# A change to a kernel

A Trainium2 kernel in raw Bass. Each change is traced through the code before it is run; then its result is given, and at the end why.

## The inputs

The reference program's inputs, by name, type and shape:

~~~text
L0_attn_a_x: float32 [2, 1024, 128]
L0_attn_a_w_attn: float32 [128, 384]
L0_attn_a_w_proj: float32 [128, 128]
L0_attn_a_lambda_q1: float32 [4]
L0_attn_a_lambda_q2: float32 [4]
L0_attn_a_lambda_k1: float32 [4]
L0_attn_a_lambda_k2: float32 [4]
L0_attn_a_gamma: float32 [8]
L0_attn_b_Wq: float32 [128, 1024]
L0_attn_b_bq: float32 [1024]
L0_attn_b_Wk: float32 [128, 1024]
L0_attn_b_bk: float32 [1024]
L0_attn_b_Wv: float32 [128, 1024]
L0_attn_b_bv: float32 [1024]
L0_attn_b_Wo: float32 [1024, 128]
L0_attn_b_bo: float32 [128]
L0_ffn_W: float32 [128, 128]
L0_ffn_Wp: float32 [32, 128]
L0_ffn_bp: float32 [32]
L0_ffn_sim: float32 [32, 4]
L0_ffn_temp: float32 [1]
L0_ffn_Wd0: float32 [1, 128]
L0_ffn_Wu0: float32 [128, 1]
L0_ffn_Wd1: float32 [2, 128]
L0_ffn_Wu1: float32 [128, 2]
L0_ffn_Wd2: float32 [4, 128]
L0_ffn_Wu2: float32 [128, 4]
L0_ffn_Wd3: float32 [8, 128]
L0_ffn_Wu3: float32 [128, 8]
~~~

## The kernel

This version passes the check below. Parts that the changes do not touch are left out, as marked.

~~~python
from contextlib import ExitStack
import concourse.bass as bass
from concourse import mybir
F32 = mybir.dt.float32
BF16 = mybir.dt.bfloat16
ALU = mybir.AluOpType
ACT = mybir.ActivationFunctionType
X = mybir.AxisListType.X
P = 128
D = 128
BATCH = 2
T = 1024
NT = T // P
TILES = BATCH * NT
EPS = 1e-5
NEG = -1e30
BIG = 3e38
LAMBDA_INIT = 0.2
A_HD = 4
A_V = 8
GROUPS = 8
TERM_Q = (0, 0, 1, 0, 1, 2)
TERM_K = (0, 1, 0, 2, 1, 0)
M_ROW = len(TERM_Q) * A_HD
H = 16
C = 64
HID = H * C
JB = 4
CHUNKS = C // JB
POOL_HEADS = 5
P_RING = 4
EV_RING = 2
NORM_AT = 3
QKV_AT = (5, 6, 8)
TAKE_AT = (6, 7, 9)
MAX_AT = (8, 10, 11)
PROJ = 32
E = 4
R_PAD = 8
CLAMP_MAX = 4.605170185988092
FT = 4
class Count:
    def __init__(self, sem, per, first=0):
        self.sem, self.per, self.first, self.n = sem, per, first, 0
    def at(self, it, k):
        return it * self.per + (self.first + k)
    def next(self, it):
        self.n += 1
        return self.at(it, self.n)
    def check(self):
        assert self.n == self.per, (self.sem, self.n, self.per)
def phase_a1(nc, x_all, w, ident, rows_q, rows_k, v_nat, pw):
    S = TILES // FT
    with ExitStack() as ctx:
        sb = lambda n, s, d=F32: ctx.enter_context(nc.sbuf_tensor("a1_" + n, s, d))
        sem = lambda n, per: Count(ctx.enter_context(nc.semaphore("a1_" + n)), per)
        xn = sb("xn", [P, FT, D])
        sq = sb("sq", [P, FT, D])
        st = sb("st", [P, 4, FT])
        xnT = sb("xnT", [P, FT * P])
        res = sb("res", [P, FT * P])
        ps_t = ctx.enter_context(nc.psum_tensor("a1_ps_t", [P, FT * P], F32))
        ps = ctx.enter_context(nc.psum_tensor("a1_ps", [P, 3, FT * P], F32))
        dve_step = sem("dve_step", 19)
        rstd_ready = sem("rstd_ready", 1)
        xnT_psum = sem("xnT_psum", 1)
        xnT_ready = sem("xnT_ready", 1)
        qkv_psum = sem("qkv_psum", 3)
        block = ctx.enter_context(nc.Block())
        @block.vector
        def _(dve):
            with dve.Fori(0, S) as s:
                layernorm(nc, dve, dve_step, x_all[:, bass.ds(s * FT, FT), :], xn, sq, st, rstd_ready, s)
                for i, rows in enumerate((rows_q, rows_k)):
                    dve.wait_ge(qkv_psum.sem, qkv_psum.at(s, i + 1))
                    nc.vector.tensor_scalar(res[:], ps[:, i, :], 1.0 / A_HD if i == 0 else 1.0, None, ALU.mult).then_inc(dve_step.sem, 1)
                    dve.wait_ge(dve_step.sem, dve_step.next(s))
                    for part in range(3):
                        dst = rows[:, part, bass.ds(s * FT * P, FT * P)]
                        nc.vector.tensor_copy(dst, res[:]).then_inc(dve_step.sem, 1)
                        dve.wait_ge(dve_step.sem, dve_step.next(s))
                        if part < 2:
                            nc.vector.tensor_tensor(res[:], res[:], dst, ALU.subtract).then_inc(dve_step.sem, 1)
                            dve.wait_ge(dve_step.sem, dve_step.next(s))
                dve.wait_ge(qkv_psum.sem, qkv_psum.at(s, 3))
                nc.vector.tensor_copy(v_nat[:, bass.ds(s * FT, FT), :], ps[:, 2, :].rearrange("p (n d) -> p n d", n=FT)).then_inc(dve_step.sem, 1)
                dve.wait_ge(dve_step.sem, dve_step.next(s))
            dve_step.check()
        @block.gpsimd
        def _(pool):
            with pool.Fori(0, S) as s:
                pool.wait_ge(dve_step.sem, dve_step.at(s, 5))
                nc.gpsimd.tensor_tensor(st[:, 3, :], st[:, 2, :], pw[:, 0:FT], ALU.pow).then_inc(rstd_ready.sem, 1)
        @block.scalar
        def _(act):
            with act.Fori(0, S) as s:
                act.wait_ge(xnT_psum.sem, xnT_psum.at(s, 1))
                nc.scalar.copy(xnT[:], ps_t[:]).then_inc(xnT_ready.sem, 1)
        @block.tensor
        def _(pe):
            with pe.Fori(0, S) as s:
                pe.wait_ge(dve_step.sem, dve_step.at(s, 6))
                for n in range(FT):
                    last = nc.tensor.transpose(ps_t[:, n * P:(n + 1) * P], xn[:, n, :], ident[:])
                last.then_inc(xnT_psum.sem, 1)
                pe.wait_ge(xnT_ready.sem, xnT_ready.at(s, 1))
                for i in range(2):
                    nc.tensor.matmul(ps[:, i, :], w[:, i * D:(i + 1) * D], xnT[:], start=True, stop=True).then_inc(qkv_psum.sem, 1)
                for n in range(FT):
                    last = nc.tensor.matmul(ps[:, 2, n * P:(n + 1) * P], xnT[:, n * P:(n + 1) * P], w[:, 2 * D:3 * D],
                                            start=True, stop=True)
                last.then_inc(qkv_psum.sem, 1)
def layernorm(nc, dve, dve_step, x, xn, sq, st, rstd_ready, s):
    n = xn.shape[1]
    bc = lambda i: st[:, i, :].unsqueeze(2).broadcast_to([P, n, D])
    nc.vector.tensor_reduce(st[:, 0, :], x, X, ALU.add).then_inc(dve_step.sem, 1)
    dve.wait_ge(dve_step.sem, dve_step.next(s))
    nc.vector.scalar_tensor_tensor(xn[:], bc(0), -1.0 / D, x, ALU.mult, ALU.add).then_inc(dve_step.sem, 1)
    dve.wait_ge(dve_step.sem, dve_step.next(s))
    nc.vector.tensor_tensor(sq[:], xn[:], xn[:], ALU.mult).then_inc(dve_step.sem, 1)
    dve.wait_ge(dve_step.sem, dve_step.next(s))
    nc.vector.tensor_reduce(st[:, 1, :], sq[:], X, ALU.add).then_inc(dve_step.sem, 1)
    dve.wait_ge(dve_step.sem, dve_step.next(s))
    nc.vector.tensor_scalar(st[:, 2, :], st[:, 1, :], 1.0 / D, EPS, ALU.mult, ALU.add).then_inc(dve_step.sem, 1)
    dve.wait_ge(dve_step.sem, dve_step.next(s))
    dve.wait_ge(rstd_ready.sem, rstd_ready.at(s, 1))
    nc.vector.tensor_tensor(xn[:], xn[:], bc(3), ALU.mult).then_inc(dve_step.sem, 1)
    dve.wait_ge(dve_step.sem, dve_step.next(s))
def phase_a2(nc, rows_q, rows_k, v_nat, att, k):
    with ExitStack() as ctx:
        sb = lambda n, s, d=F32: ctx.enter_context(nc.sbuf_tensor("a2_" + n, s, d))
        sem = lambda n, per, first=0: Count(ctx.enter_context(nc.semaphore("a2_" + n)), per, first)
# ... lines 133 to 141 left out
        ps = ctx.enter_context(nc.psum_tensor("a2_ps", [P, 8, 512], F32))
# ... lines 143 to 146 left out
        units = [(t, (0, 1, 2, 3)) for t in range(4)] + [(t, hh) for t in range(4, NT) for hh in ((0, 1), (2, 3))]
        sc_psum = sem("sc_psum", len(units))
        max_done = sem("max_done", len(units))
        steps = [(sbk, hh) for sbk in range(NT) for hh in range(4)]
        st_psum = sem("st_psum", len(steps))
        exp_done = sem("exp_done", len(steps))
        av_done = sem("av_done", len(steps), 1)
        o_copied = sem("o_copied", 1)
        oT_psum = sem("oT_psum", 1)
        v1_ready = sem("v1_ready", 1)
        block = ctx.enter_context(nc.Block())
        def base(u):
            return 4 * (u % 2)
        @block.gpsimd
        def _(pool):
            nc.gpsimd.memset(mrows[:], 0.0).then_inc(ready.sem, 1)
            nc.gpsimd.memset(v1[:, :, :, A_V + 1:], 0.0)
            nc.gpsimd.memset(v1[:, :, :, 0:A_V], 0.0)
            nc.gpsimd.memset(v1[:, :, :, A_V:A_V + 1], 1.0).then_inc(ready.sem, 1)
        @block.tensor
        def _(pe):
            pe.wait_ge(ready.sem, 2)
            pe.sem_inc(av_done.sem, 1)
            with pe.Fori(0, BATCH) as b, pe.Fori(0, GROUPS) as g:
                it = b * GROUPS + g
                def spread(sel, rows, bank, stop):
                    for half in range(2):
                        for part in range(3):
                            last = nc.tensor.matmul(ps[:, bank + half, :], sel[:, part, bass.ds(g * P, P)],
                                                    rows[:, part, bass.ds(b * T + half * 512, 512)],
                                                    start=part == 0, stop=stop and part == 2)
                    return last
                pe.wait_ge(dve_step.sem, dve_step.at(it, 0))
                spread(k["sel_q"], rows_q, 0, True).then_inc(rows_psum.sem, 1)
                spread(k["sel_k"], rows_k, 2, True).then_inc(rows_psum.sem, 1)
                pe.wait_ge(rows_sb.sem, rows_sb.at(it, 2))
                for u, (t, heads) in enumerate(units):
                    if u >= 2:
                        pe.wait_ge(max_done.sem, max_done.at(it, u - 1))
                    n = (t + 1) * P
                    for i, hh in enumerate(heads):
                        r = slice(32 * hh, 32 * hh + 32)
                        bank = base(u) + i * (4 // len(heads))
                        for c in range(0, n, 512):
                            w = min(512, n - c)
                            nc.tensor.matmul(ps[:, bank + c // 512, 0:w], rq[r, t * P:(t + 1) * P], rk[r, c:c + w],
                                             start=True, stop=c + w < n)
                        c = t * P
                        last = nc.tensor.matmul(ps[:, bank + c // 512, c % 512:c % 512 + P], k["ident_b"][:], k["mask"][:],
                                                start=False, stop=True)
                    last.then_inc(sc_psum.sem, 1)
                pe.wait_ge(dve_step.sem, dve_step.at(it, 5))
# ... lines 199 to 205 left out
                LAG = 3
                def values(n):
                    sbk, hh = steps[n]
                    pe.wait_ge(exp_done.sem, exp_done.at(it, n + 1))
                    t0 = sbk * P
                    for lo, hi in ((0, 512), (512, T)):
                        lo = max(lo, t0)
                        if lo < hi:
                            last = nc.tensor.matmul(ps[32 * hh:32 * hh + 32, 6 + lo // 512, lo % 512:(hi - 1) % 512 + 1],
                                                    v1[:, sbk, hh // 2, :], ex[:, n % 4, lo - t0:hi - t0],
                                                    start=sbk == 0, stop=sbk == (3 if hi == 512 else NT - 1))
                    last.then_inc(av_done.sem, 1)
                for n, (sbk, hh) in enumerate(steps):
                    if n >= 3:
                        pe.wait_ge(exp_done.sem, exp_done.at(it, n - 2))
# ... lines 221 to 223 left out
                    for c in range(0, width, 512):
                        w = min(512, width - c)
                        last = nc.tensor.matmul(ps[:, bank + c // 512, 0:w], rk[r, sbk * P:(sbk + 1) * P],
                                                rq[r, sbk * P + c:sbk * P + c + w], start=True, stop=c > 0)
                        if c == 0:
                            last = nc.tensor.matmul(ps[:, bank, 0:P], k["ident_b"][:], k["mask_t"][:], start=False, stop=True)
                    last.then_inc(st_psum.sem, 1)
                    if n >= LAG:
                        values(n - LAG)
                for n in range(len(steps) - LAG, len(steps)):
                    values(n)
                pe.wait_ge(o_copied.sem, o_copied.at(it, 1))
# ... lines 236 to 239 left out
        def _(act):
            with act.Fori(0, BATCH) as b, act.Fori(0, GROUPS) as g:
                it = b * GROUPS + g
                flat = lambda lo: ps[:, lo:lo + 2, :].rearrange("p a b -> p (a b)")
                act.wait_ge(rows_psum.sem, rows_psum.at(it, 1))
                nc.scalar.copy(rq[:], flat(0)).then_inc(rows_sb.sem, 1)
                act.wait_ge(rows_psum.sem, rows_psum.at(it, 2))
                nc.scalar.activation(rk[:], flat(2), ACT.Identity, bias=k["one_rows"][:]).then_inc(rows_sb.sem, 1)
                act.wait_ge(rows_psum.sem, rows_psum.at(it, 3))
                nc.scalar.copy(rq[:], flat(0)).then_inc(rows_sb.sem, 1)
                for n, (sbk, hh) in enumerate(steps):
                    act.wait_ge(st_psum.sem, st_psum.at(it, n + 1))
                    if n >= 4:
                        act.wait_ge(av_done.sem, av_done.at(it, n - 3))
                    width = T - sbk * P
                    nc.scalar.activation(ex[:, n % 4, 0:width], flat(2 * (n % 3))[:, 0:width], ACT.Exp).then_inc(exp_done.sem, 1)
                act.wait_ge(av_done.sem, av_done.at(it, len(steps)))
                nc.scalar.copy(o_sb[:], flat(6)).then_inc(o_copied.sem, 1)
        @block.vector
        def _(dve):
            dve.wait_ge(ready.sem, 2)
            dve.sem_inc(dve_step.sem, 1)
            with dve.Fori(0, BATCH) as b, dve.Fori(0, GROUPS) as g:
                it = b * GROUPS + g
                dve.wait_ge(av_done.sem, av_done.at(it, 0))
                nc.vector.tensor_copy(
                    v1[:, :, :, 0:A_V],
                    v_nat[:, bass.ds(b * NT, NT), bass.ds(g * 2 * A_V, 2 * A_V)].rearrange("p n (v c) -> p n v c", v=2)).then_inc(v1_ready.sem, 1)
                for u, (t, heads) in enumerate(units):
                    dve.wait_ge(sc_psum.sem, sc_psum.at(it, u + 1))
                    n = (t + 1) * P
                    src = ps[:, base(u):base(u) + 4, :].rearrange("p (h a) c -> p h (a c)", h=len(heads))[:, :, 0:n]
                    nc.vector.tensor_reduce(negm[:, t, heads[0]:heads[-1] + 1], src, X, ALU.max, negate=True).then_inc(max_done.sem, 1)
                dve.wait_ge(max_done.sem, max_done.at(it, len(units)))
                for part in range(3):
                    dst = mrows[:].rearrange("p n (h r) -> p n h r", h=4)[:, :, :, M_ROW + part]
                    nc.vector.tensor_copy(dst, negm[:]).then_inc(dve_step.sem, 1)
                    dve.wait_ge(dve_step.sem, dve_step.next(it))
                    if part < 2:
                        nc.vector.tensor_tensor(negm[:], negm[:], dst, ALU.subtract).then_inc(dve_step.sem, 1)
                        dve.wait_ge(dve_step.sem, dve_step.next(it))
                dve.wait_ge(oT_psum.sem, oT_psum.at(it, 1))
                o4 = ps[:, 0:2, :].rearrange("p a (n h c) -> p (a n) h c", n=4, h=4)
                nc.vector.reciprocal(rd[:], o4[:, :, :, A_V]).then_inc(dve_step.sem, 1)
                dve.wait_ge(dve_step.sem, dve_step.next(it))
                sub1 = rd[:].rearrange("p n (v s) -> p n v s", s=2)[:, :, :, 1]
                nc.vector.tensor_scalar(sub1, sub1, k["lam"][:], None, ALU.mult).then_inc(dve_step.sem, 1)
                dve.wait_ge(dve_step.sem, dve_step.next(it))
                for n in range(0, NT, 2):
                    nc.vector.tensor_tensor(oh[:, n:n + 2], o4[:, n:n + 2, :, 0:A_V],
                                            rd[:, n:n + 2].unsqueeze(3).broadcast_to([P, 2, 4, A_V]), ALU.mult).then_inc(dve_step.sem, 1)
                    dve.wait_ge(dve_step.sem, dve_step.next(it))
                oh5 = oh[:].rearrange("p n (v s) c -> p n v s c", s=2)
                dst = att[:, bass.ds(b * NT, NT), bass.ds(g * 2 * A_V, 2 * A_V)].rearrange("p n (v c) -> p n v c", v=2)
                nc.vector.tensor_tensor(dst, oh5[:, :, :, 0, :], oh5[:, :, :, 1, :], ALU.subtract).then_inc(dve_step.sem, 1)
                dve.wait_ge(dve_step.sem, dve_step.next(it))
            dve_step.check()
def phase_a3(nc, x_all, att, w_proj, ident, gamma8, pw):
    S = TILES // FT
    HV = D // A_V
    with ExitStack() as ctx:
        sb = lambda n, s, d=F32: ctx.enter_context(nc.sbuf_tensor("a3_" + n, s, d))
        sem = lambda n, per: Count(ctx.enter_context(nc.semaphore("a3_" + n)), per)
# ... lines 303 to 306 left out
        ps_t = ctx.enter_context(nc.psum_tensor("a3_ps_t", [P, FT * P], F32))
        ps_o = ctx.enter_context(nc.psum_tensor("a3_ps_o", [P, FT, D], F32))
# ... lines 309 to 315 left out
        def _(dve):
            with dve.Fori(0, S) as s:
                a = att[:, bass.ds(s * FT, FT), :].rearrange("p n (h c) -> p (n h) c", c=A_V)
                nc.vector.tensor_tensor(sq[:], a, a, ALU.mult).then_inc(dve_step.sem, 1)
                dve.wait_ge(dve_step.sem, dve_step.next(s))
                nc.vector.tensor_reduce(ms[:, 0, :], sq[:], X, ALU.add).then_inc(dve_step.sem, 1)
                dve.wait_ge(dve_step.sem, dve_step.next(s))
                nc.vector.tensor_scalar(ms[:, 1, :], ms[:, 0, :], 1.0 / A_V, EPS, ALU.mult, ALU.add).then_inc(dve_step.sem, 1)
                dve.wait_ge(dve_step.sem, dve_step.next(s))
                dve.wait_ge(rms_ready.sem, rms_ready.at(s, 1))
                nc.vector.tensor_tensor(nrm[:], a, ms[:, 2, :].unsqueeze(2).broadcast_to([P, FT * HV, A_V]), ALU.mult).then_inc(dve_step.sem, 1)
                dve.wait_ge(dve_step.sem, dve_step.next(s))
                nc.vector.tensor_tensor(nrm[:], nrm[:], gamma8[:].unsqueeze(1).broadcast_to([P, FT * HV, A_V]), ALU.mult).then_inc(dve_step.sem, 1)
                dve.wait_ge(dve_step.sem, dve_step.next(s))
                dve.wait_ge(o_psum.sem, o_psum.at(s, 1))
                xs = x_all[:, bass.ds(s * FT, FT), :]
                nc.vector.tensor_tensor(xs, ps_o[:], xs, ALU.add).then_inc(dve_step.sem, 1)
                dve.wait_ge(dve_step.sem, dve_step.next(s))
            dve_step.check()
        @block.gpsimd
        def _(pool):
            with pool.Fori(0, S) as s:
                pool.wait_ge(dve_step.sem, dve_step.at(s, 3))
                nc.gpsimd.tensor_tensor(ms[:, 2, :], ms[:, 1, :], pw[:, 0:FT * HV], ALU.pow).then_inc(rms_ready.sem, 1)
        @block.scalar
        def _(act):
            with act.Fori(0, S) as s:
                act.wait_ge(nT_psum.sem, nT_psum.at(s, 1))
                nc.scalar.copy(nT[:], ps_t[:]).then_inc(nT_ready.sem, 1)
        @block.tensor
        def _(pe):
            with pe.Fori(0, S) as s:
                pe.wait_ge(dve_step.sem, dve_step.at(s, 5))
                for n in range(FT):
                    last = nc.tensor.transpose(ps_t[:, n * P:(n + 1) * P],
                                               nrm[:, n * HV:(n + 1) * HV, :].rearrange("p h c -> p (h c)"), ident[:])
                last.then_inc(nT_psum.sem, 1)
                pe.wait_ge(nT_ready.sem, nT_ready.at(s, 1))
                for n in range(FT):
                    last = nc.tensor.matmul(ps_o[:, n, :], nT[:, n * P:(n + 1) * P], w_proj[:], start=True, stop=True)
                last.then_inc(o_psum.sem, 1)
def phase_f(nc, tag, x_all, k, out_dram):
    S = TILES // FT
    with ExitStack() as ctx:
        sb = lambda n, s, d=F32: ctx.enter_context(nc.sbuf_tensor(f"{tag}_{n}", s, d))
        sem = lambda n, per: Count(ctx.enter_context(nc.semaphore(f"{tag}_{n}")), per)
# ... lines 362 to 371 left out
        psum = lambda n, s: ctx.enter_context(nc.psum_tensor(f"{tag}_{n}", s, F32))
# ... lines 373 to 388 left out
        stored = ctx.enter_context(nc.semaphore(f"{tag}_stored"))
        block = ctx.enter_context(nc.Block())
        @block.vector
        def _(dve):
            with dve.Fori(0, S) as s:
# ... lines 394 to 397 left out
                dve.wait_ge(p_psum.sem, p_psum.at(s, 1))
                nc.vector.tensor_scalar(pr[:, 0, :], ps_p[:], k["bp"][:], None, ALU.add).then_inc(dve_step.sem, 1)
                dve.wait_ge(dve_step.sem, dve_step.next(s))
                nc.vector.tensor_tensor(pr[:, 1, :], pr[:, 0, :], pr[:, 0, :], ALU.mult).then_inc(dve_step.sem, 1)
# ... lines 402 to 416 left out
                dve.wait_ge(exp_done.sem, exp_done.at(s, 1))
                nc.vector.tensor_reduce(row(3), g[:, 2], X, ALU.add).then_inc(dve_step.sem, 1)
                dve.wait_ge(dve_step.sem, dve_step.next(s))
                nc.vector.reciprocal(row(4), row(3)).then_inc(dve_step.sem, 1)
# ... lines 421 to 440 left out
                dve.wait_ge(o_psum.sem, o_psum.at(s, 1))
                nc.vector.tensor_tensor(xs, ps_o[:], xs, ALU.add).then_inc(dve_step.sem, 1)
                dve.wait_ge(dve_step.sem, dve_step.next(s))
            dve_step.check()
        @block.gpsimd
        def _(pool):
            with pool.Fori(0, S) as s:
                pool.wait_ge(dve_step.sem, dve_step.at(s, 5))
                nc.gpsimd.tensor_tensor(st[:, 3, :], st[:, 2, :], k["pw"][:, 0:FT], ALU.pow).then_inc(rstd_ready.sem, 1)
                pool.wait_ge(dve_step.sem, dve_step.at(s, 9))
                nc.gpsimd.tensor_tensor(r1[:, 7, :], lg[:, :, E], k["ph"][:, 0:FT], ALU.pow).then_inc(rstd_ready.sem, 1)
        @block.scalar
        def _(act):
            with act.Fori(0, S) as s:
                act.wait_ge(xnT_psum.sem, xnT_psum.at(s, 1))
                nc.scalar.copy(xnT[:], ps_t[:]).then_inc(xnT_ready.sem, 1)
                act.wait_ge(dve_step.sem, dve_step.at(s, 14))
                nc.scalar.activation(g[:, 2], g[:, 1], ACT.Exp).then_inc(exp_done.sem, 1)
                act.wait_ge(dT_psum.sem, dT_psum.at(s, 1))
                nc.scalar.copy(downT[:], ps_dT[:]).then_inc(dT_ready.sem, 1)
        @block.tensor
        def _(pe):
            with pe.Fori(0, S) as s:
                tile = lambda n: slice(n * P, (n + 1) * P)
                pe.wait_ge(dve_step.sem, dve_step.at(s, 6))
                for n in range(FT):
                    last = nc.tensor.transpose(ps_t[:, tile(n)], xn[:, n, :], k["ident"][:])
                last.then_inc(xnT_psum.sem, 1)
                pe.wait_ge(xnT_ready.sem, xnT_ready.at(s, 1))
                nc.tensor.matmul(ps_p[:], k["wpT"][:], xnT[:], start=True, stop=True).then_inc(p_psum.sem, 1)
                for n in range(FT):
                    nc.tensor.matmul(ps_d[:, n, :], xnT[:, tile(n)], k["wdT"][:], start=True, stop=True)
                pe.wait_ge(dve_step.sem, dve_step.at(s, 8))
                for n in range(FT):
                    nc.tensor.matmul(ps_l[:, n, 0:E], pr[:, 0, tile(n)], k["simn"][:], start=True, stop=True)
                    last = nc.tensor.matmul(ps_l[:, n, E:E + 1], pr[:, 1, tile(n)], k["ones32"][:, 0:1], start=True, stop=True)
                last.then_inc(l_psum.sem, 1)
                pe.wait_ge(dve_step.sem, dve_step.at(s, 24))
                for n in range(FT):
                    last = nc.tensor.transpose(ps_dT[:, tile(n)], down[:, n].rearrange("p e r -> p (e r)"), k["ident"][:])
                last.then_inc(dT_psum.sem, 1)
                pe.wait_ge(dT_ready.sem, dT_ready.at(s, 1))
                for n in range(FT):
                    nc.tensor.matmul(ps_o[:, n, :], xnT[:, tile(n)], k["wT"][:], start=True, stop=False)
                    last = nc.tensor.matmul(ps_o[:, n, :], downT[:, tile(n)], k["wu"][:], start=False, stop=True)
                last.then_inc(o_psum.sem, 1)
        if out_dram is not None:
            @block.sync
            def _(sp):
                for s in range(S):
                    sp.wait_ge(dve_step.sem, (s + 1) * dve_step.per)
                    sp.dma_start(out_dram[:, s * FT:(s + 1) * FT, :], x_all[:, s * FT:(s + 1) * FT, :]).then_inc(stored, 16)
                sp.wait_ge(stored, 16 * S)
def phase_b(nc, x_all, k):
    with ExitStack() as ctx:
        sb = lambda n, s, d=F32: ctx.enter_context(nc.sbuf_tensor("b_" + n, s, d))
        sem = lambda n, per: Count(ctx.enter_context(nc.semaphore("b_" + n)), per)
        xn = sb("xn", [P, 1, D])
        sq = sb("sq", [P, 1, D])
        st = sb("st", [P, 4, 1])
        xnT = sb("xnT", [P, P])
        q = sb("q", [P, 2, H, C])
        key = sb("key", [P, 2, H, C])
        val = sb("val", [P, 2, H, C])
        m = sb("m", [P, 2, H, C])
        kmin = sb("kmin", [P, H, C])
        o = sb("o", [P, H, C])
        osum = sb("osum", [P, 1, D])
        p_ring = sb("p_ring", [P, P_RING, H * JB * C])
        ev_ring = sb("ev_ring", [P, EV_RING, H * JB * C])
        oT = sb("oT", [P, HID])
        acc = ctx.enter_context(nc.psum_tensor("b_acc", [P, 4, H, C // 2], F32))
        stage = ctx.enter_context(nc.psum_tensor("b_stage", [P, 4, 512], F32))
        xn_step = sem("xn_step", 6)
        m_step = sem("m_step", 5)
        o_step = sem("o_step", 4)
        x_step = sem("x_step", 2)
        rstd_ready = sem("rstd_ready", 1)
        xnT_psum = sem("xnT_psum", 1)
        xnT_ready = sem("xnT_ready", 1)
        qkv_psum = sem("qkv_psum", 3)
        qkv_taken = sem("qkv_taken", 3)
        product = sem("product", 2 * CHUNKS)
        shifted = sem("shifted", CHUNKS)
        exp_done = sem("exp_done", CHUNKS)
        ev_dve = sem("ev_dve", CHUNKS)
        ev_pool = sem("ev_pool", CHUNKS)
        paired = sem("paired", 2 * CHUNKS)
        summed = sem("summed", CHUNKS)
        oT_psum = sem("oT_psum", 1)
        oT_ready = sem("oT_ready", 1)
        o_psum = sem("o_psum", 1)
        block = ctx.enter_context(nc.Block())
        DH = H - POOL_HEADS
        def all_tiles(eng, tile):
            tile(0, 0, True, False)
            with eng.Fori(0, (TILES - 2) // 2) as u:
                tile(2 * u + 1, 1, False, False)
                tile(2 * u + 2, 0, False, False)
            tile(TILES - 1, 1, False, True)
        def chunk(ring, c):
            n = C - JB * c
            return ring[:, c % ring.shape[1], 0:H * JB * n].rearrange("p (h j i) -> p h j i", h=H, j=JB)
        def keys(t, buf, c, h=slice(0, H)):
            n = C - JB * c
            return t[:, buf, h, JB * c:JB * c + JB].unsqueeze(3).broadcast_to([P, t[:, buf, h].shape[1], JB, n])
        def queries(t, buf, c):
            n = C - JB * c
            return t[:, buf, :, JB * c:C].unsqueeze(2).broadcast_to([P, H, JB, n])
        def flat(t, buf):
            return t[:, buf].rearrange("p h c -> p (h c)")
        def ahead_of(it, buf, last, c, lag):
            if c + lag < CHUNKS:
                return it, buf, c + lag
            return None if last else (it + 1, 1 - buf, c + lag - CHUNKS)
        @block.vector
        def _(dve):
            def multiply(it, buf, c, first):
                if c >= P_RING or not first:
                    dve.wait_ge(summed.sem, summed.at(it, c - P_RING + 1))
                pc = chunk(p_ring, c)
                nc.vector.tensor_tensor(pc, queries(q, buf, c), keys(key, buf, c), ALU.mult).then_inc(product.sem, 1)
                dve.wait_ge(product.sem, product.at(it, 2 * c + 1))
                corner = pc[:, :, :, 0:JB]
                nc.vector.tensor_tensor(corner, corner, k["corner"][:].unsqueeze(1).broadcast_to([P, H, JB, JB]),
                                        ALU.min).then_inc(product.sem, 1)
            def norm(it):
                xn_step.n = 0
                layernorm(nc, dve, xn_step, x_all[:, bass.ds(it, 1), :], xn, sq, st, rstd_ready, it)
            def take(it, buf, i):
                dst, bias = ((q, "bq8"), (key, "bk"), (val, "bv"))[i]
                dve.wait_ge(qkv_psum.sem, qkv_psum.at(it, i + 1))
                src = stage[:, 2 * (i % 2):2 * (i % 2) + 2, :].rearrange("p a b -> p (a b)")
                nc.vector.scalar_tensor_tensor(flat(dst, buf), src, 0.125 if i == 0 else 1.0, k[bias][:],
                                               ALU.mult, ALU.add).then_inc(qkv_taken.sem, 1)
            def maxima(it, buf, part):
                if part == 0:
                    dve.wait_ge(qkv_taken.sem, qkv_taken.at(it, 2))
                    nc.vector.tensor_tensor_scan(flat(m, buf), k["reset_max"][:], flat(key, buf), 0.0,
                                                 ALU.min, ALU.max).then_inc(m_step.sem, 1)
                elif part == 1:
                    nc.vector.tensor_tensor_scan(kmin[:].rearrange("p h c -> p (h c)"), k["reset_min"][:], flat(key, buf), 0.0,
                                                 ALU.max, ALU.min).then_inc(m_step.sem, 1)
                else:
                    dve.wait_ge(m_step.sem, m_step.at(it, 2))
                    nc.vector.tensor_tensor(m[:, buf], m[:, buf], q[:, buf], ALU.mult).then_inc(m_step.sem, 1)
                    nc.vector.tensor_tensor(kmin[:], kmin[:], q[:, buf], ALU.mult).then_inc(m_step.sem, 1)
                    dve.wait_ge(m_step.sem, m_step.at(it, 4))
                    nc.vector.tensor_tensor(m[:, buf], m[:, buf], kmin[:], ALU.max).then_inc(m_step.sem, 1)
                    dve.wait_ge(m_step.sem, m_step.at(it, 5))
            def divide(it):
                dve.wait_ge(summed.sem, summed.at(it, CHUNKS))
                halves = [slice(0, C // 2), slice(C // 2, C)]
                for half in range(2):
                    nc.vector.reciprocal(kmin[:, :, halves[half]], acc[:, 2 + half]).then_inc(o_step.sem, 1)
                dve.wait_ge(o_step.sem, o_step.at(it, 2))
                for half in range(2):
                    nc.vector.tensor_tensor(o[:, :, halves[half]], acc[:, half], kmin[:, :, halves[half]],
                                            ALU.mult).then_inc(o_step.sem, 1)
            def residual(it):
                dve.wait_ge(o_psum.sem, o_psum.at(it, 1))
                nc.vector.tensor_tensor(osum[:, 0, :], stage[:, 2, 0:D], k["bo"][:], ALU.add).then_inc(x_step.sem, 1)
                dve.wait_ge(x_step.sem, x_step.at(it, 1))
                xs = x_all[:, bass.ds(it, 1), :]
                nc.vector.tensor_tensor(xs, xs, osum[:], ALU.add).then_inc(x_step.sem, 1)
            def tile(it, buf, first, last):
                for c in range(CHUNKS):
                    coming = ahead_of(it, buf, last, c, 2)
                    if coming:
                        multiply(*coming, first and c + 2 < CHUNKS)
                    pc, ev = chunk(p_ring, c), chunk(ev_ring, c)
                    dve.wait_ge(exp_done.sem, exp_done.at(it, c + 1))
                    if c >= EV_RING or not first:
                        dve.wait_ge(summed.sem, summed.at(it, c - EV_RING + 1))
                    nc.vector.tensor_tensor(ev[:, 0:DH], pc[:, 0:DH], keys(val, buf, c, slice(0, DH)),
                                            ALU.mult).then_inc(ev_dve.sem, 1)
                    dve.wait_ge(ev_dve.sem, ev_dve.at(it, c + 1))
                    dve.wait_ge(ev_pool.sem, ev_pool.at(it, c + 1))
                    nc.vector.tensor_tensor(pc[:, :, 0:2], pc[:, :, 0:2], pc[:, :, 2:4], ALU.add).then_inc(paired.sem, 1)
                    nc.vector.tensor_tensor(ev[:, :, 0:2], ev[:, :, 0:2], ev[:, :, 2:4], ALU.add).then_inc(paired.sem, 1)
                    if not first and c == 2:
                        residual(it - 1)
                    if last:
                        continue
                    if c == NORM_AT:
                        norm(it + 1)
                    if c in TAKE_AT:
                        take(it + 1, 1 - buf, TAKE_AT.index(c))
                    if c in MAX_AT:
                        maxima(it + 1, 1 - buf, MAX_AT.index(c))
                divide(it)
            norm(0)
            for i in range(3):
                take(0, 0, i)
            for part in range(3):
                maxima(0, 0, part)
            multiply(0, 0, 0, True)
            multiply(0, 0, 1, True)
            all_tiles(dve, tile)
            residual(TILES - 1)
        @block.gpsimd
        def _(pool):
            def root(it):
                pool.wait_ge(xn_step.sem, xn_step.at(it, 5))
                nc.gpsimd.tensor_tensor(st[:, 3, :], st[:, 2, :], k["pw"][:, 0:1], ALU.pow).then_inc(rstd_ready.sem, 1)
            def shift(it, buf, c):
                pool.wait_ge(product.sem, product.at(it, 2 * c + 2))
                pc = chunk(p_ring, c)
                nc.gpsimd.tensor_tensor(pc, pc, queries(m, buf, c), ALU.subtract).then_inc(shifted.sem, 1)
            def tile(it, buf, first, last):
                for c in range(CHUNKS):
                    coming = ahead_of(it, buf, last, c, 1)
                    if coming:
                        shift(*coming)
                    pool.wait_ge(exp_done.sem, exp_done.at(it, c + 1))
                    if c >= EV_RING or not first:
                        pool.wait_ge(summed.sem, summed.at(it, c - EV_RING + 1))
                    pc, ev = chunk(p_ring, c), chunk(ev_ring, c)
                    nc.gpsimd.tensor_tensor(ev[:, DH:H], pc[:, DH:H], keys(val, buf, c, slice(DH, H)),
                                            ALU.mult).then_inc(ev_pool.sem, 1)
                    if not last and c == NORM_AT:
                        root(it + 1)
            root(0)
            shift(0, 0, 0)
            all_tiles(pool, tile)
        @block.scalar
        def _(act):
            def copy_xnT(it):
                act.wait_ge(xnT_psum.sem, xnT_psum.at(it, 1))
                nc.scalar.copy(xnT[:], stage[:, 0, 0:P]).then_inc(xnT_ready.sem, 1)
            def copy_oT(it):
                act.wait_ge(oT_psum.sem, oT_psum.at(it, 1))
                nc.scalar.copy(oT[:], stage[:, 0:2, :].rearrange("p a b -> p (a b)")).then_inc(oT_ready.sem, 1)
            def tile(it, buf, first, last):
                for c in range(CHUNKS):
                    act.wait_ge(shifted.sem, shifted.at(it, c + 1))
                    pc = p_ring[:, c % P_RING, 0:H * JB * (C - JB * c)]
                    nc.scalar.activation(pc, pc, ACT.Exp).then_inc(exp_done.sem, 1)
                    if not first and c == 1:
                        copy_oT(it - 1)
                    if not last and c == NORM_AT + 1:
                        copy_xnT(it + 1)
            copy_xnT(0)
            all_tiles(act, tile)
            copy_oT(TILES - 1)
        @block.tensor
        def _(pe):
            def turn_xn(it):
                pe.wait_ge(xn_step.sem, xn_step.at(it, 6))
                nc.tensor.transpose(stage[:, 0, 0:P], xn[:, 0, :], k["ident"][:]).then_inc(xnT_psum.sem, 1)
            def qkv(it, i):
                pe.wait_ge(xnT_ready.sem, xnT_ready.at(it, 1))
                if i == 2:
                    pe.wait_ge(qkv_taken.sem, qkv_taken.at(it, 1))
                for half in range(2):
                    last = nc.tensor.matmul(stage[:, 2 * (i % 2) + half, :], xnT[:],
                                            k["wqkv"][:, i, half * 512:(half + 1) * 512], start=True, stop=True)
                last.then_inc(qkv_psum.sem, 1)
            def turn_o(it):
                pe.wait_ge(o_step.sem, o_step.at(it, 4))
                of = o[:].rearrange("p h c -> p (h c)")
                for i in range(HID // P):
                    last = nc.tensor.transpose(stage[:, i // 4, i % 4 * P:(i % 4 + 1) * P], of[:, i * P:(i + 1) * P],
                                               k["ident"][:])
                last.then_inc(oT_psum.sem, 1)
            def project(it):
                pe.wait_ge(oT_ready.sem, oT_ready.at(it, 1))
                for i in range(HID // P):
                    last = nc.tensor.matmul(stage[:, 2, 0:D], oT[:, i * P:(i + 1) * P], k["wo"][:, i, :],
                                            start=i == 0, stop=i == HID // P - 1)
                last.then_inc(o_psum.sem, 1)
            def tile(it, buf, first, last_tile):
                for c in range(CHUNKS):
                    if c == 0 and not first:
                        pe.wait_ge(o_step.sem, o_step.at(it - 1, 4))
                    pe.wait_ge(paired.sem, paired.at(it, 2 * c + 2))
                    j0, n = JB * c, C - JB * c
                    for w, ring in enumerate((ev_ring, p_ring)):
                        src = chunk(ring, c)
                        for half in range(2):
                            lo, hi = max(j0, half * 32), half * 32 + 32
                            if lo >= hi:
                                continue
                            for j in range(2):
                                last = nc.tensor.matmul(acc[:, 2 * w + half, :, lo - 32 * half:], k["ident"][:],
                                                        src[:, :, j, lo - j0:hi - j0],
                                                        start=c == 0 and j == 0, stop=hi - j0 <= JB and j == 1)
                    last.then_inc(summed.sem, 1)
                    if not first and c == 0:
                        turn_o(it - 1)
                    if not first and c == 1:
                        project(it - 1)
                    if last_tile:
                        continue
                    if c == NORM_AT + 1:
                        turn_xn(it + 1)
                    if c in QKV_AT:
                        qkv(it + 1, QKV_AT.index(c))
            turn_xn(0)
            for i in range(3):
                qkv(0, i)
            all_tiles(pe, tile)
            turn_o(TILES - 1)
            project(TILES - 1)
def build(nc, a, out):
    with ExitStack() as ctx, ExitStack() as ctx_a:
        sb = lambda n, s, d=F32: ctx.enter_context(nc.sbuf_tensor(n, s, d))
        sb_a = lambda n, s, d=F32: ctx_a.enter_context(nc.sbuf_tensor(n, s, d))
        x_all = sb("x_all", [P, TILES, D])
        k = {}
        for name, shape, dt in (
            ("ident", [P, P], F32), ("wT", [P, D], F32), ("wpT", [P, PROJ], F32), ("wdT", [P, E * R_PAD], F32),
            ("wu", [E * R_PAD, D], F32), ("bp", [PROJ, 1], F32), ("sim", [PROJ, E], F32), ("temp", [PROJ, 1], F32),
            ("rank4", [P, E], F32), ("wqkv", [P, 3, HID], F32), ("bq8", [P, HID], F32), ("bk", [P, HID], F32),
            ("bv", [P, HID], F32), ("bo", [P, D], F32), ("wo", [P, HID // P, D], F32), ("corner", [P, JB, JB], F32),
            ("reset_max", [P, HID], F32), ("reset_min", [P, HID], F32),
        ):
            k[name] = sb("k_" + name, shape, dt)
        loads = list(k)
        for name, shape in (("pw", [P, 64]), ("ph", [P, 64]), ("ones32", [PROJ, PROJ]), ("simn", [PROJ, E]), ("lam", [P, 1]),
                            ("gamma8", [P, A_V]), ("tmp", [P, 4, A_HD])):
            k[name] = sb("k_" + name, shape)
        t32 = sb("t32", [PROJ, 6, E])
        for name, shape, dt in (
            ("w_attn", [P, 3 * D], F32), ("w_proj", [P, D], F32), ("ident_b", [P, P], BF16), ("mask", [P, P], BF16),
            ("mask_t", [P, P], BF16), ("sel_q", [P, 3, GROUPS * P], BF16), ("sel_k", [P, 3, GROUPS * P], BF16),
            ("one_rows", [P, 1], F32), ("lams", [P, 4, A_HD], F32), ("gamma", [P, A_V], F32),
        ):
            k[name] = sb_a("k_" + name, shape, dt)
            loads.append(name)
        loaded = ctx.enter_context(nc.semaphore("loaded"))
        filled = ctx.enter_context(nc.semaphore("filled"))
        dve_step = Count(ctx.enter_context(nc.semaphore("k_dve_step")), 0)
        act_step = Count(ctx.enter_context(nc.semaphore("k_act_step")), 0)
        pool_step = Count(ctx.enter_context(nc.semaphore("k_pool_step")), 0)
        norm_psum = ctx.enter_context(nc.semaphore("norm_psum"))
        with ExitStack() as ctx2:
            ps = ctx2.enter_context(nc.psum_tensor("k_ps", [PROJ, E], F32))
            block = ctx2.enter_context(nc.Block())
            n_loads = 16 * (len(loads) + 1)
            @block.sync
            def _(sp):
                sp.dma_start(x_all[:], a["x"]).then_inc(loaded, 16)
                for name in loads[0::2]:
                    sp.dma_start(k[name][:], a[name]).then_inc(loaded, 16)
            @block.scalar
            def _(act):
                for name in loads[1::2]:
                    act.dma_start(k[name][:], a[name]).then_inc(loaded, 16)
                act.wait_ge(dve_step.sem, dve_step.at(0, 2))
                nc.scalar.activation(k["lams"][:, 0, 0:2], k["lams"][:, 2, 0:2], ACT.Exp).then_inc(act_step.sem, 1)
                act.wait_ge(dve_step.sem, dve_step.at(0, 3))
                nc.scalar.activation(t32[:, 4, 1:2], t32[:, 4, 0:1], ACT.Exp).then_inc(act_step.sem, 1)
            @block.gpsimd
            def _(pool):
                nc.gpsimd.memset(k["pw"][:], -0.5).then_inc(filled, 1)
                nc.gpsimd.memset(k["ph"][:], 0.5).then_inc(filled, 1)
                nc.gpsimd.memset(k["ones32"][:], 1.0).then_inc(filled, 1)
                pool.wait_ge(filled, 3)
                pool.wait_ge(dve_step.sem, dve_step.at(0, 5))
                nc.gpsimd.tensor_tensor(t32[:, 2, :], t32[:, 1, :], k["ph"][0:PROJ, 0:E], ALU.pow).then_inc(pool_step.sem, 1)
            @block.tensor
            def _(pe):
                pe.wait_ge(filled, 3)
                pe.wait_ge(dve_step.sem, dve_step.at(0, 4))
                nc.tensor.matmul(ps[:], k["ones32"][:], t32[:, 0, :], start=True, stop=True).then_inc(norm_psum, 1)
            @block.vector
            def _(dve):
                dve.wait_ge(loaded, n_loads)
                lams = k["lams"]
                nc.vector.tensor_tensor(k["tmp"][:, 0:2, :], lams[:, 0:4:2, :], lams[:, 1:4:2, :], ALU.mult).then_inc(dve_step.sem, 1)
                dve.wait_ge(dve_step.sem, dve_step.next(0))
                nc.vector.tensor_reduce(lams[:, 2, 0:2], k["tmp"][:, 0:2, :], X, ALU.add).then_inc(dve_step.sem, 1)
                dve.wait_ge(dve_step.sem, dve_step.next(0))
                nc.vector.tensor_scalar(t32[:, 4, 0:1], k["temp"][:], CLAMP_MAX, None, ALU.min).then_inc(dve_step.sem, 1)
                dve.wait_ge(dve_step.sem, dve_step.next(0))
                nc.vector.tensor_tensor(t32[:, 0, :], k["sim"][:], k["sim"][:], ALU.mult).then_inc(dve_step.sem, 1)
                dve.wait_ge(dve_step.sem, dve_step.next(0))
                dve.wait_ge(norm_psum, 1)
                nc.vector.tensor_copy(t32[:, 1, :], ps[:]).then_inc(dve_step.sem, 1)
                dve.wait_ge(dve_step.sem, dve_step.next(0))
                dve.wait_ge(pool_step.sem, pool_step.at(0, 1))
                nc.vector.tensor_scalar(t32[:, 3, :], t32[:, 2, :], 1e-12, None, ALU.max).then_inc(dve_step.sem, 1)
                dve.wait_ge(dve_step.sem, dve_step.next(0))
                nc.vector.reciprocal(t32[:, 5, :], t32[:, 3, :]).then_inc(dve_step.sem, 1)
                dve.wait_ge(dve_step.sem, dve_step.next(0))
                nc.vector.tensor_tensor(t32[:, 0, :], k["sim"][:], t32[:, 5, :], ALU.mult).then_inc(dve_step.sem, 1)
                dve.wait_ge(dve_step.sem, dve_step.next(0))
                dve.wait_ge(act_step.sem, act_step.at(0, 2))
                nc.vector.tensor_scalar(k["simn"][:], t32[:, 0, :], t32[:, 4, 1:2], None, ALU.mult).then_inc(dve_step.sem, 1)
                dve.wait_ge(dve_step.sem, dve_step.next(0))
                nc.vector.tensor_tensor(k["tmp"][:, 3, 0:1], lams[:, 0, 0:1], lams[:, 0, 1:2], ALU.subtract).then_inc(dve_step.sem, 1)
                dve.wait_ge(dve_step.sem, dve_step.next(0))
                nc.vector.tensor_scalar(k["lam"][:], k["tmp"][:, 3, 0:1], LAMBDA_INIT, None, ALU.add).then_inc(dve_step.sem, 1)
                dve.wait_ge(dve_step.sem, dve_step.next(0))
                nc.vector.tensor_scalar(k["bq8"][:], k["bq8"][:], 0.125, None, ALU.mult).then_inc(dve_step.sem, 1)
                dve.wait_ge(dve_step.sem, dve_step.next(0))
                nc.vector.tensor_scalar(k["gamma8"][:], k["gamma"][:], 1.0 - LAMBDA_INIT, None, ALU.mult).then_inc(dve_step.sem, 1)
                dve.wait_ge(dve_step.sem, dve_step.next(0))
# ... lines 840 to 850 left out
def kernel(**inputs):
# ... lines 852 to 856 left out
    A, B, F = "L0_attn_a_", "L0_attn_b_", "L0_ffn_"
# ... lines 858 to 883 left out
    for name, terms in (("sel_q", TERM_Q), ("sel_k", TERM_K)):
        sel = np.zeros((P, 3, GROUPS, 4, 32), np.float32)
        for g in range(GROUPS):
            for h in range(4):
                for t, part in enumerate(terms):
                    for d in range(A_HD):
                        sel[(4 * g + h) * A_HD + d, part, g, h, t * A_HD + d] = 1.0
# ... lines 891 to 894 left out
    arrays["rank4"] = rows(np.arange(E, 0, -1).astype(np.float32))
    corner = np.full((JB, JB), BIG, np.float32)
    for j in range(JB):
        corner[j, :j] = -1e38
    arrays["corner"] = rows(corner)
    first = (np.arange(HID) % C == 0)
    arrays["reset_max"] = rows(np.where(first, -BIG, BIG).astype(np.float32))
    arrays["reset_min"] = rows(np.where(first, BIG, -BIG).astype(np.float32))
    nc = bacc.Bacc("TRN2", target_bir_lowering=False, num_devices=1)
    feeds, args = {}, {}
    for name, v in arrays.items():
        v = np.ascontiguousarray(v)
        feeds[f"in_{name}"] = v
        args[name] = nc.dram_tensor(f"in_{name}", v.shape, mybir.dt.from_np(v.dtype), kind="ExternalInput").ap()
    args["x"] = args["x"].rearrange("b (n p) d -> p (b n) d", p=P)
    out = nc.dram_tensor("out", x.shape, F32, kind="ExternalOutput").ap()
# ... lines 911 to 914 left out
~~~

## The check

Each version is built for the chip and then run in the instruction-level simulator with its race detector on. The run must end, and the outputs must be finite and agree with the reference within bounds. A version can fail by a data race, a semaphore race, a deadlock, NaN or inf, wrong values, a read of memory that it has not written, or a refusal by the build. The simulator fills memory that was never written with NaN and refuses most reads of bytes that still belong to an earlier tile.

## Change 1, to the kernel above

~~~diff
--- before.py
+++ after.py
@@ -25,15 +25,20 @@
 H = 16
 C = 64
 HID = H * C
-JB = 4
+JB = 2
 CHUNKS = C // JB
 POOL_HEADS = 5
-P_RING = 4
-EV_RING = 2
-NORM_AT = 3
-QKV_AT = (5, 6, 8)
-TAKE_AT = (6, 7, 9)
-MAX_AT = (8, 10, 11)
+P_RING = 8
+EV_RING = 4
+MULTIPLY_AHEAD = 5
+SHIFT_AHEAD = 3
+FOLD_EV = tuple(range(CHUNKS))
+FOLD_P = tuple(range(24, CHUNKS))
+TURN_O_AT, COPY_O_AT, PROJECT_AT, RESIDUAL_AT = 1, 4, 5, 7
+NORM_AT, TURN_XN_AT, COPY_XN_AT = 5, 6, 9
+QKV_AT = (9, 10, 12)
+TAKE_AT = (11, 12, 14)
+MAX_AT = (15, 16, 17)
 PROJ = 32
 E = 4
 R_PAD = 8
@@ -525,7 +530,7 @@
         exp_done = sem("exp_done", CHUNKS)
         ev_dve = sem("ev_dve", CHUNKS)
         ev_pool = sem("ev_pool", CHUNKS)
-        paired = sem("paired", 2 * CHUNKS)
+        folded = sem("folded", len(FOLD_EV) + len(FOLD_P))
         summed = sem("summed", CHUNKS)
         oT_psum = sem("oT_psum", 1)
         oT_ready = sem("oT_ready", 1)
@@ -564,6 +569,14 @@
                 corner = pc[:, :, :, 0:JB]
                 nc.vector.tensor_tensor(corner, corner, k["corner"][:].unsqueeze(1).broadcast_to([P, H, JB, JB]),
                                         ALU.min).then_inc(product.sem, 1)
+            def fold(it, c):
+                if c in FOLD_EV or c in FOLD_P:
+                    dve.wait_ge(ev_dve.sem, ev_dve.at(it, c + 1))
+                    dve.wait_ge(ev_pool.sem, ev_pool.at(it, c + 1))
+                for ring, which in ((ev_ring, FOLD_EV), (p_ring, FOLD_P)):
+                    if c in which:
+                        t = chunk(ring, c)
+                        nc.vector.tensor_tensor(t[:, :, 0], t[:, :, 0], t[:, :, 1], ALU.add).then_inc(folded.sem, 1)
             def norm(it):
                 xn_step.n = 0
                 layernorm(nc, dve, xn_step, x_all[:, bass.ds(it, 1), :], xn, sq, st, rstd_ready, it)
@@ -605,20 +618,18 @@
                 nc.vector.tensor_tensor(xs, xs, osum[:], ALU.add).then_inc(x_step.sem, 1)
             def tile(it, buf, first, last):
                 for c in range(CHUNKS):
-                    coming = ahead_of(it, buf, last, c, 2)
+                    coming = ahead_of(it, buf, last, c, MULTIPLY_AHEAD)
                     if coming:
-                        multiply(*coming, first and c + 2 < CHUNKS)
+                        multiply(*coming, first and c + MULTIPLY_AHEAD < CHUNKS)
                     pc, ev = chunk(p_ring, c), chunk(ev_ring, c)
                     dve.wait_ge(exp_done.sem, exp_done.at(it, c + 1))
                     if c >= EV_RING or not first:
                         dve.wait_ge(summed.sem, summed.at(it, c - EV_RING + 1))
                     nc.vector.tensor_tensor(ev[:, 0:DH], pc[:, 0:DH], keys(val, buf, c, slice(0, DH)),
                                             ALU.mult).then_inc(ev_dve.sem, 1)
-                    dve.wait_ge(ev_dve.sem, ev_dve.at(it, c + 1))
-                    dve.wait_ge(ev_pool.sem, ev_pool.at(it, c + 1))
-                    nc.vector.tensor_tensor(pc[:, :, 0:2], pc[:, :, 0:2], pc[:, :, 2:4], ALU.add).then_inc(paired.sem, 1)
-                    nc.vector.tensor_tensor(ev[:, :, 0:2], ev[:, :, 0:2], ev[:, :, 2:4], ALU.add).then_inc(paired.sem, 1)
-                    if not first and c == 2:
+                    if c > 0:
+                        fold(it, c - 1)
+                    if not first and c == RESIDUAL_AT:
                         residual(it - 1)
                     if last:
                         continue
@@ -628,14 +639,15 @@
                         take(it + 1, 1 - buf, TAKE_AT.index(c))
                     if c in MAX_AT:
                         maxima(it + 1, 1 - buf, MAX_AT.index(c))
+                fold(it, CHUNKS - 1)
                 divide(it)
             norm(0)
             for i in range(3):
                 take(0, 0, i)
             for part in range(3):
                 maxima(0, 0, part)
-            multiply(0, 0, 0, True)
-            multiply(0, 0, 1, True)
+            for c in range(MULTIPLY_AHEAD):
+                multiply(0, 0, c, True)
             all_tiles(dve, tile)
             residual(TILES - 1)
         @block.gpsimd
@@ -649,7 +661,7 @@
                 nc.gpsimd.tensor_tensor(pc, pc, queries(m, buf, c), ALU.subtract).then_inc(shifted.sem, 1)
             def tile(it, buf, first, last):
                 for c in range(CHUNKS):
-                    coming = ahead_of(it, buf, last, c, 1)
+                    coming = ahead_of(it, buf, last, c, SHIFT_AHEAD)
                     if coming:
                         shift(*coming)
                     pool.wait_ge(exp_done.sem, exp_done.at(it, c + 1))
@@ -661,7 +673,8 @@
                     if not last and c == NORM_AT:
                         root(it + 1)
             root(0)
-            shift(0, 0, 0)
+            for c in range(SHIFT_AHEAD):
+                shift(0, 0, c)
             all_tiles(pool, tile)
         @block.scalar
         def _(act):
@@ -676,9 +689,9 @@
                     act.wait_ge(shifted.sem, shifted.at(it, c + 1))
                     pc = p_ring[:, c % P_RING, 0:H * JB * (C - JB * c)]
                     nc.scalar.activation(pc, pc, ACT.Exp).then_inc(exp_done.sem, 1)
-                    if not first and c == 1:
+                    if not first and c == COPY_O_AT:
                         copy_oT(it - 1)
-                    if not last and c == NORM_AT + 1:
+                    if not last and c == COPY_XN_AT:
                         copy_xnT(it + 1)
             copy_xnT(0)
             all_tiles(act, tile)
@@ -713,26 +726,30 @@
                 for c in range(CHUNKS):
                     if c == 0 and not first:
                         pe.wait_ge(o_step.sem, o_step.at(it - 1, 4))
-                    pe.wait_ge(paired.sem, paired.at(it, 2 * c + 2))
+                    pe.wait_ge(ev_dve.sem, ev_dve.at(it, c + 1))
+                    pe.wait_ge(ev_pool.sem, ev_pool.at(it, c + 1))
+                    if c in FOLD_EV or c in FOLD_P:
+                        pe.wait_ge(folded.sem, folded.at(it, sum(f <= c for f in FOLD_EV + FOLD_P)))
                     j0, n = JB * c, C - JB * c
-                    for w, ring in enumerate((ev_ring, p_ring)):
+                    for w, (ring, which) in enumerate(((ev_ring, FOLD_EV), (p_ring, FOLD_P))):
                         src = chunk(ring, c)
+                        last_j = 0 if c in which else JB - 1
                         for half in range(2):
                             lo, hi = max(j0, half * 32), half * 32 + 32
                             if lo >= hi:
                                 continue
-                            for j in range(2):
+                            for j in range(last_j + 1):
                                 last = nc.tensor.matmul(acc[:, 2 * w + half, :, lo - 32 * half:], k["ident"][:],
                                                         src[:, :, j, lo - j0:hi - j0],
-                                                        start=c == 0 and j == 0, stop=hi - j0 <= JB and j == 1)
+                                                        start=c == 0 and j == 0, stop=hi - j0 <= JB and j == last_j)
                     last.then_inc(summed.sem, 1)
-                    if not first and c == 0:
+                    if not first and c == TURN_O_AT:
                         turn_o(it - 1)
-                    if not first and c == 1:
+                    if not first and c == PROJECT_AT:
                         project(it - 1)
                     if last_tile:
                         continue
-                    if c == NORM_AT + 1:
+                    if c == TURN_XN_AT:
                         turn_xn(it + 1)
                     if c in QKV_AT:
                         qkv(it + 1, QKV_AT.index(c))
~~~

### Trace

1. The hunks in order, facts only.
- Constants: `JB` 4→2, so `CHUNKS` 16→32; `P_RING` 8, `EV_RING` 4; lookaheads 5 and 3; `FOLD_EV` all chunks, `FOLD_P` chunks 24–31; new positions for norm, transposes, projection, residual, qkv, take and maxima.
- Semaphore `paired` (32) becomes `folded` (32+8=40).
- New `fold`: adds row j=1 of a chunk into row j=0, in `ev_ring` and for c≥24 in `p_ring`.
- DVE `tile`: multiply 5 ahead, two immediate waits and two pair additions removed, `fold(it, c - 1)` after the ev product, `fold(it, 31)` before `divide`, five prologue multiplies.
- Pool: shift 3 ahead, three prologue shifts. ACT: copies at c=4 and c=9.
- PE: waits `ev_dve`, `ev_pool`, `folded`; row count by `last_j`; transposes and projection moved.

2. Shapes and space. `p_ring` was 4 × 16·4·64 fp32 = 65,536 bytes per partition; it is now 8 × 16·2·64 fp32 = 65,536. `ev_ring` stays 32,768. `corner` shrinks to [P,2,2], and the host array is built from the same `JB`, with only corner[1,0] = -1e38. The semaphore count is unchanged.

3. Slots. 32 is divisible by 8 and by 4, so chunk 0 of the next tile continues the ring at slot 0. The last chunk has n=2: `pc` is [P,16,2,2], exp covers 64 elements, and fold takes [P,16,2] operands. These are plain SBUF fp32 tensors on the Vector engine, and all indices are in range.

4. Can `multiply` overwrite a p slot still in use? At iteration c it writes c'=c+5 after `summed.at(it, c' - P_RING + 1)`, that is, after chunk c'-8=c-3 is summed. For c=3, c'=8 waits for count 1, chunk 0. The old wait chain went through `paired`, whose DVE instructions followed both ev products. Now PE itself runs `pe.wait_ge(ev_dve.sem, ...)` and `pe.wait_ge(ev_pool.sem, ...)`, so `summed` still implies that the exp, both readers and the fold of that chunk are finished. In tile 0, c'=5,6,7 enter fresh slots. At c=27 the call is (it+1, 0), its `first` is False, and the wait is (it+1)·32-7, chunk 24 of this tile. The slot reuse is ordered.

5. Can that wait deadlock? It needs chunk c-3 summed, hence fold(c-3), issued in DVE iteration c-2. The worst boundary, c=31 with c'=4, needs count 29: chunk 28, folded at iteration 29. The ev wait at c needs chunk c-4, folded at c-3. Pool has the same ev wait, and its shift(c+3) needs a product issued at DVE iteration c-2. At pool c=31 the shift is (it+1, 2), while DVE has issued up to (it+1, 4) before its fold(31) waits for pool. No cycle.

6. Is `fold` ordered against its own inputs? It waits `ev_dve.at(it, c + 1)` and `ev_pool.at(it, c + 1)` before writing. For p chunk 24, both readers of `pc` are done by then, and exp earlier still. The Trainium skill's Vector page warns that the DRAIN after every DVE op does not make a same-engine read after write safe; the `ev_dve` wait, moved into `fold`, does. The product of chunk c issued just before fold(c-1) uses other slots.

7. Does PE wait for the right fold count? c=0: 1. c=23: 24. c=24: 25+1=26. c=31: 32+8=40, equal to `per`. DVE increments ev then p within each chunk, so count 26 includes p fold 24. Only DVE increments the semaphore. The count agrees.

8. Accumulation. At c=0 each of four banks gets a `start` matmul with 16·32=512 columns; ev has only j=0, p has j=0 then j=1. For c=15, half 0 has 32-30=2 columns and stops at `last_j` (0 for ev, 1 for p). For c=16 half 0 is skipped. For c=31 half 1 stops with both rings folded. No bank is started twice in a tile, so the PSUM page's rule about a second `first_mm` clearing an open group is not met. For p c<24 both rows are added by PE; for c≥24 row 0 already holds the sum. Each row is counted once.

9. Stage banks 0 and 1. turn_o at c=1 follows the o_step wait, hence DVE `divide`, issued after take 2 at c=14. ACT copies at c=4; PE `project` at c=5 waits `oT_ready`. turn_xn at c=6 writes bank 0 after that. copy_xnT at ACT c=9 waits `xnT_psum`; qkv 0 at PE c=9 waits `xnT_ready`. qkv 2 at c=12 waits `qkv_taken` 1 from DVE c=11. Every engine change has a wait.

10. Stage banks 2 and 3. project at c=5 writes bank 2; residual reads it at DVE c=7. qkv 1 at PE c=10 overwrites it. Does anything order the overwrite after that read? PE has waited `ev_dve.at(it, 11)`, incremented by DVE's iteration 10; residual's first instruction was waited through `x_step.at(it, 1)` at iteration 7. Closed.

11. Do the moved stages block each other? norm at DVE c=5 waits for pool's root at c=5; pool needs product 8 (DVE c=3), exp 5 and two summed chunks (fold 1 at DVE c=2). exp 5 follows copy_oT, needing turn_o after chunk 1, also available. Residual at c=7 needs project after chunk 5, folded at c=6. Take 0 at 11 needs chunk 9, folded at 10; take 1 at 12 needs chunk 10, folded at 11 before that iteration's take; take 2 at 14 needs chunk 12, folded at 13. No cycle.

12. Next tile's operands. maxima at 15, 16, 17 follow takes at 11 and 12, with `qkv_taken.at(it, 2)` and the m_step waits. The first multiply for it+1 is at c=27, so product implies `m` is final for pool's shift at c=29. `val` has no direct wait for `qkv_taken` 3; its write at c=14 precedes multi-instruction waited chains (maxima at 17, products from 27) before any reader, and a later DVE completion on its strict FIFO queue is what orders it. The old `m`, `q`, `val` readers of that buffer belong to tile it-1, ended before `divide(it-1)`. `kmin` is rewritten at 16 after the old divide, and its m_step 5 wait precedes the new divide.

13. Last tile: no lookahead into a next tile, fold(31) then `divide`, then turn_o, copy_oT, project and residual as before. Largest counter: product 16·64=1024. The Trainium skill gives no semaphore value limit at that size. The omitted parts of `build` and `kernel` are not judged.

14. Weighing: no fault was found. The riskiest new access is fold's in-place write to a `p_ring` slot pool may be reading, closed by `dve.wait_ge(ev_pool.sem, ev_pool.at(it, c + 1))`; next is qkv 1 over residual's bank, closed by PE's `ev_dve` wait. Residual risk lies in the unprinted lines and the doubled unrolled body. The forecast is a pass.

Verdict before the run: it passes the check (chance of passing: 90 in 100).

### Result

The version passed the check.

## Why change 1 passed

A near version deadlocked:

~~~text
DeadlockException: Deadlock detected!
simulate(): machine quiescent with 43 timeline(s) still parked — deadlock:
  core 0 I-1685: parked on SemWait { wait: SyncWait { sync_type: semaphore, id: 150, ant_name: Some("b_exp_done"), wait_mode: sem_ge_imm, wait_value: Some(8), wait_reg: None }, receive_overhead_ns: 11 }
  core 0 I-3477: parked on SemWait { wait: SyncWait { sync_type: semaphore, id: 150, ant_name: Some("b_exp_done"), wait_mode: sem_ge_imm, wait_value: Some(8), wait_reg: None }, receive_overhead_ns: 8 }
[cut]
~~~

From that version to this one:

~~~diff
--- before.py
+++ after.py
@@ -35,9 +35,9 @@
 FOLD_EV = tuple(range(CHUNKS))
 FOLD_P = tuple(range(24, CHUNKS))
-NORM_AT = 5
-QKV_AT = (8, 9, 11)
-TAKE_AT = (9, 10, 12)
-MAX_AT = (13, 14, 15)
-PROJECT_AT = 3
+TURN_O_AT, COPY_O_AT, PROJECT_AT, RESIDUAL_AT = 1, 4, 5, 7
+NORM_AT, TURN_XN_AT, COPY_XN_AT = 5, 6, 9
+QKV_AT = (9, 10, 12)
+TAKE_AT = (11, 12, 14)
+MAX_AT = (15, 16, 17)
 PROJ = 32
 E = 4
@@ -630,5 +630,5 @@
                     if c > 0:
                         fold(it, c - 1)
-                    if not first and c == PROJECT_AT + 1:
+                    if not first and c == RESIDUAL_AT:
                         residual(it - 1)
                     if last:
@@ -690,7 +690,7 @@
                     pc = p_ring[:, c % P_RING, 0:H * JB * (C - JB * c)]
                     nc.scalar.activation(pc, pc, ACT.Exp).then_inc(exp_done.sem, 1)
-                    if not first and c == PROJECT_AT:
+                    if not first and c == COPY_O_AT:
                         copy_oT(it - 1)
-                    if not last and c == NORM_AT + 1:
+                    if not last and c == COPY_XN_AT:
                         copy_xnT(it + 1)
             copy_xnT(0)
@@ -744,5 +744,5 @@
                                                         start=c == 0 and j == 0, stop=hi - j0 <= JB and j == last_j)
                     last.then_inc(summed.sem, 1)
-                    if not first and c == PROJECT_AT - 1:
+                    if not first and c == TURN_O_AT:
                         turn_o(it - 1)
                     if not first and c == PROJECT_AT:
@@ -750,5 +750,5 @@
                     if last_tile:
                         continue
-                    if c == NORM_AT + 1:
+                    if c == TURN_XN_AT:
                         turn_xn(it + 1)
                     if c in QKV_AT:
~~~

The easiest place to break was liveness around the next tile's transpose. After `exp` of chunk c, ACT may stop in `copy_xnT`, which waits for `xnT_psum`. PE issues `turn_xn(it + 1)` only after chunk 6's matmuls, which wait for `folded` to cover chunk 6. DVE runs `fold(it, c - 1)` for chunk 6 in iteration 7, after `dve.wait_ge(exp_done.sem, exp_done.at(it, c + 1))`, value 8 in tile 0. ACT must therefore issue the exp of chunk 7 before it blocks.

`if not last and c == COPY_XN_AT:` with `COPY_XN_AT` 9 guarantees this: exps 0 to 9 come first, and their shifts and products are issued by Pool iteration 6 and DVE iteration 4.

The near version had `c == NORM_AT + 1` on both ACT and PE, so 6. ACT waited for `turn_xn` after exp 6, PE for fold 6, DVE for exp 7, and ACT could not reach exp 7. Both printed waits, I-1685 and I-3477, are parked on `b_exp_done` at 8. They are likely DVE and Pool at c=7 of tile 0; the message names no engine and is cut. The rule, that a wait must not depend on work queued behind it in the same engine's program, follows from the code. The `copy_oT` position closes likewise: `turn_o` needs fold 1 from DVE iteration 2, while ACT has issued exps 0 to 4.

On a chip. No chip run of this version is shown, and a pass in the simulator leaves that open.

The trace in hindsight. The forecast was right, but the deciding cycle was not tested. Step 9 says "copy_xnT at ACT c=9 waits `xnT_psum`" only for bank order. Step 11 closes "No cycle" without following fold 6 back to exp 7 and ACT's place in its own queue. Its `copy_oT` remark is the same kind of check, only brief. Steps 4 to 7 recount correctly: counts 25 and 29 at the tile boundary, folds 24, 26 and 40. The pass settles, for the simulator, step 12's doubt over `val` and `qkv_taken`, and the doubts over the left-out lines of `build` and `kernel` in step 13.

To carry over. When a fold or similar step is deferred to the next iteration of one engine, check for each blocking copy on another engine whose wait needs that deferred step that it comes after every instruction of its own queue which that deferred step needs.
